# A change to a kernel

A Trainium2 kernel in raw Bass. Each change is traced through the code before it is run; then its result is given, and at the end why.

## The inputs

From the reference program:

~~~python
kernel_name = 'mk_xattn_ffn_d2_seqx_r8_c159d5'
~~~

The reference program's inputs, by name, type and shape:

~~~text
x: float32 [32, 64, 512]
ctx_4096: float32 [32, 64, 512]
mask_BxSxS2_ff1: float32 [32, 64, 64]
mask_1x1xSxS2_ff0: float32 [1, 1, 64, 64]
L0_xattn_wq: float32 [512, 4096]
L0_xattn_wk: float32 [512, 1024]
L0_xattn_wv: float32 [512, 1024]
L0_xattn_wo: float32 [4096, 512]
L0_ffn_qweight_gu: uint32 [64, 2752]
L0_ffn_qzeros_gu: uint32 [4, 344]
L0_ffn_scales_gu: float32 [4, 2752]
L0_ffn_g_idx_gu: int32 [512]
L0_ffn_qweight_down: uint32 [172, 512]
L0_ffn_qzeros_down: uint32 [10, 64]
L0_ffn_scales_down: float32 [10, 512]
L0_ffn_g_idx_down: int32 [1376]
L1_xattn_q_proj_w: float32 [4096, 512]
L1_xattn_k_proj_w: float32 [1024, 512]
L1_xattn_v_proj_w: float32 [1024, 512]
L1_xattn_o_proj_w: float32 [512, 4096]
L1_xattn_q_norm_w: float32 [128]
L1_xattn_k_norm_w: float32 [128]
L1_ffn_Wq: float32 [64, 512]
L1_ffn_Wr: float32 [48, 64]
L1_ffn_aux_keys: float32 [128, 64]
L1_ffn_aux_values: float32 [128, 512]
L1_ffn_Wvd: float32 [32, 512]
L1_ffn_Wvu: float32 [512, 32]
L1_ffn_Wu1: float32 [128, 512]
L1_ffn_bu1: float32 [128]
L1_ffn_Wu2: float32 [1, 128]
L1_ffn_bu2: float32 [1]
L1_ffn_gate_w1: float32 []
L1_ffn_gate_bias: float32 []
L1_ffn_log_rel: float32 [128]
~~~

## The kernel

This version passes the check below. Parts that the changes do not touch are left out, as marked.

~~~python
from contextlib import ExitStack
import numpy as np
import concourse.bass as bass
from concourse import mybir
F32 = mybir.dt.float32
F16 = mybir.dt.float16
BF16 = mybir.dt.bfloat16
U32 = mybir.dt.uint32
I32 = mybir.dt.int32
U8 = mybir.dt.uint8
ALU = mybir.AluOpType
ACTF = mybir.ActivationFunctionType
AX = mybir.AxisListType.X
NB, SQ, D = 32, 64, 512
T = NB * SQ
# ... lines 16 to 18 left out
NC = T // TC
BC = TC // SQ
INTER = 1376
NSLOT, BOT, RDIM, VB = 128, 64, 48, 32
LN_EPS = 1e-5
ISQ = float(1.0 / np.sqrt(np.float32(DH)))
BIG = 1e30
# ... lines 26 to 28 left out
UNITS = [
# ... lines 30 to 33 left out
NU = len(UNITS[0])
# ... lines 35 to 39 left out
    def of(self, key=None, n=1):
        self.count += n
        self.value[key] = self.count
        return self.handle
# ... lines 44 to 51 left out
        self.do, self.real, self.passed = do, real, {}
    def wait_ge(self, signal, key):
        self.wait_count(signal, signal.value[key] if self.real else 0)
# ... lines 55 to 59 left out
def build(nc, din, out):
    ctx = ExitStack()
    with ctx:
# ... lines 63 to 65 left out
        def signal(name):
            s = Signal(ctx.enter_context(nc.semaphore("s_" + name)))
            every.append(s)
            return s
        X = sb("X", [128, T // 128, D], F32)
# ... lines 71 to 76 left out
        CST = sb("CST", [128, 260], F32)
# ... lines 78 to 81 left out
        PB = [ctx.enter_context(nc.psum_tensor(f"PB{i}", [128, 512], F32)) for i in range(8)]
# ... lines 83 to 86 left out
        IDN = CST[:, 0:128]
# ... lines 88 to 90 left out
        def sm(n):
            a = at[0]
            at[0] += n
            assert at[0] <= 960
            return SML[:, a:a + n]
        def words(a, n, dt=F32):
            v = AR[:, a:a + n]
            return v if dt == F32 else v.bitcast(dt)
# ... lines 99 to 144 left out
        def tw(rows, n):
            o = wpos[0]
            wpos[0] += n
            assert wpos[0] <= 4096
            return STG[0:rows, o:o + n]
        WQM = tw(128, 256).rearrange("p (k n) -> p k n", k=4)
        WU1 = tw(128, 512).rearrange("p (k n) -> p k n", k=4)
        AVT = tw(128, 512).rearrange("p (k n) -> p k n", k=4)
        WVD = tw(128, 128).rearrange("p (k n) -> p k n", k=4)
        WRT, AKT = tw(64, 48), tw(64, 128)
        WVU, AV3 = tw(32, 512), tw(128, 512)
# ... lines 156 to 162 stand in the diff
                self.ht = x.rearrange("p (k t) -> p k t", k=4)
                self.qy, self.ug = k[:, 0:512], k[:, 512:1024]
# ... lines 165 to 168 left out
        PLACE = [Place(c) for c in range(NC)]
        LNS, LNM, LNV, LNR, LNC, LNN, LNK = sm(24), sm(8), sm(4), sm(4), sm(4), sm(4), sm(4)
        MXT, SMT, RCT, RSQ, HLF = sm(16), sm(16), sm(16), sm(16), sm(16)
# ... lines 172 to 177 stand in the diff
        SCALED = [("c", c) for c in range(NC)] + [("w", L, g, k) for L in range(2) for g in range(NKV) for k in range(3)] + \
            [("sc", 0), ("sc", 1), ("l1",)]
        PRP = {key: sm(6) for key in SCALED}
# ... lines 181 to 192 left out
        landed = [signal(f"landed{i}") for i in range(8)]
        k_mm, v_mm, q_mm, s_mm, pt_mm, pv_mm, wo_mm, kt_mm, qn_mm, ln_mm = \
            [signal(n) for n in ("k_mm", "v_mm", "q_mm", "s_mm", "pt_mm", "pv_mm", "wo_mm", "kt_mm", "qn_mm", "ln_mm")]
        z_mm, gu_mm, y_mm, t_mm, row_mm, all_mm = [signal(n) for n in ("z_mm", "gu_mm", "y_mm", "t_mm", "row_mm", "all_mm")]
# ... lines 197 to 204 stand in the diff
        at_lo, x_add, ln_eps, ln_x, xt_lo, uq, hf, tab, k_e, k_ms, kt_lo, q_ms, l1_ok, t_dve, fin = \
            [signal(n) for n in ("at_lo", "x_add", "ln_eps", "ln_x", "xt_lo", "uq", "hf", "tab", "k_e", "k_ms", "kt_lo", "q_ms",
                                 "l1_ok", "t_dve", "fin")]
# ... lines 208 to 215 stand in the diff
        def w(L, g, kind):
            return ("w", L, g, kind)
# ... lines 218 to 305 left out
        for c, u in ((0, 27), (1, 29)):
            for v, slot, stage in (
# ... lines 308 to 314 stand in the diff
        plan(1, 30, 9, "t_stats", 2)
        TB_TURN = {0: (2, 3, 1, 6), 1: (2, 3, 1, 6), 2: (6, 7, 6, 7), 3: (6, 7, 6, 7)}
        TB_Q, TB_UP = (1, 1, 1), (2, 2, 6)
# ... lines 318 to 328 stand in the diff
        def plan_f(s, c, slot, *stage):
            SIDE.setdefault(("f", s, c, slot), []).append(stage)
# ... lines 331 to 381 left out
        before = {x: LN_TILES[n - 2] for n, x in enumerate(LN_TILES) if n > 1}
# ... lines 383 to 398 left out
        def sync(sp):
            xv = din["x"].rearrange("(t p) d -> p t d", p=128)
            ov = out.rearrange("(t p) d -> p t d", p=128)
            sp.do.dma_start(CST[:, :], din["const_f"]).then_inc(cst_in.of("cst", 16), 16)
            sp.do.dma_start(SHC[:, :], din["const_u"]).then_inc(sh_in.of("sh", 16), 16)
            held = {}
            for key, areas in LOADS:
                for a in areas:
                    for sig, k in spent(held[a]) if a in held else ():
                        sp.wait_ge(sig, k)
                    held[a] = key
                if key[0] == "x":
                    c = key[1]
                    sp.do.dma_start(X[:, 4 * c:4 * c + 4, :], xv[:, 4 * c:4 * c + 4, :]).then_inc(x_in[c].of(key, 16), 16)
# ... lines 413 to 417 left out
                elif key[0] == "w":
                    _, L, g, kind = key
                    i = areas[0]
                    if key == w(1, 0, 0):
                        sp.wait_ge(pv_mm, (0, NU - 1, 1))
# ... lines 423 to 440 left out
                elif key[0] == "tables":
                    name, n, wd = (("scales_gu", 4, 2752), ("scales_d", 10, 512))[key[1]]
                    sp.do.dma_start(STG[0:n, 0:wd], din[name]).then_inc(landed[0].of(key, 16), 16)
                    name, n, wd, o = (("qzeros_gu", 4, 344, 2752), ("qzeros_d", 10, 64, 512))[key[1]]
                    sp.do.dma_start(STG[0:n, o:o + wd].bitcast(U32), din[name]).then_inc(landed[0].of(key, 16), 16)
# ... lines 446 to 448 left out
                elif key[0] == "gu":
                    s, n = key[1], sum(step_tiles(key[1]))
                    q = AREA[0][:, 0:8 * n].rearrange("p (k f) -> p k f", k=4)
                    for k in range(KT):
                        for j in range(2):
                            sp.do.dma_start(q[:, k, j * n:(j + 1) * n].bitcast(U32),
                                            din["qw_gu"][16 * k:16 * k + 16, j * INTER + 256 * s:j * INTER + 256 * s + n]
                                            .unsqueeze(1).to_broadcast([16, 8, n])).then_inc(landed[0].of(key, 16), 16)
                elif key[0] == "dn":
                    s = key[1]
                    q = AREA[1][:, 0:1024].rearrange("p (j f) -> p j f", j=2)
                    for j, wd in enumerate(step_tiles(s)):
                        sp.do.dma_start(q[0:wd, j, :].bitcast(U32),
                                        din["qw_d"][32 * s + 16 * j:32 * s + 16 * j + wd // 8, :]
                                        .unsqueeze(1).to_broadcast([wd // 8, 8, D])).then_inc(landed[1].of(key, 16), 16)
                elif key[0] == "l1":
                    sp.wait_ge(lo_of(w(1, 0, 2)), (w(1, 0, 2), 3))
# ... lines 466 to 468 left out
                    for half in range(2):
                        sp.do.dma_start(MASK1[64 * half:64 * half + 64, :], din["mask1"]).then_inc(mask1_in.of("mask1", 16), 16)
                else:
                    for dst, src in (
# ... lines 473 to 478 left out
                        (LREL, din["log_rel"].to_broadcast([128, NSLOT])),
                        (BU2, din["bu2"].to_broadcast([128, 1])),
                        (GWT, din["gate_w1"].to_broadcast([128, 1])),
                        (GBT, din["gate_bias"].to_broadcast([128, 1])),
# ... lines 483 to 489 stand in the diff
            emptied = [()] * 8
            def bank(i, *after):
                for sig, key in emptied[i]:
                    pe.wait_ge(sig, key)
                emptied[i] = after
                return PB[i]
# ... lines 496 to 641 left out
            def scale(key, i):
# ... lines 643 to 698 left out
            def down(s, c, t01=(0, 1, 2, 3)):
                tiles, pl, hb = step_tiles(s), place(s), (4 * s + c) % 2
                for j in range(len(tiles)):
                    pe.wait_ge(uq_hi, ("d", s, j))
                    pe.wait_ge(uq_lo, ("d", s, j))
                    pe.wait_ge(h_hi, (s, c, j))
# ... lines 705 to 714 left out
            def tail_setup(part):
                if part == 0:
# ... lines 717 to 724 left out
                    pe.do.transpose(b[0:48, 0:64], WRT, IDN[0:64, 0:64]).then_inc(t_mm.of("wr"), 1)
# ... lines 726 to 771 left out
            def t_lg(c):
                b = bank(TB_LG[c], (t_dve, ("lg", c)))
                pe.wait_ge(t_act, ("u", c))
                for t in range(4):
                    m = pe.do.matmul(b[:, t:t + 1], PLACE[c].ug[:, t * 128:(t + 1) * 128], WU2[:, 0:1], start=True, stop=True)
                m.then_inc(t_mm.of(("lg", c)), 1)
# ... lines 778 to 784 stand in the diff
            def t_mean():
                b = bank(6, (t_dve, "mean"))
                pe.wait_ge(t_act, "log")
# ... lines 788 to 799 stand in the diff
                for k in range(KT):
                    m = pe.do.matmul(b[:, 0:128], WU1[:, k, :], PLACE[3].ht[:, k, tok], start=k == 0, stop=k == 3)
                m.then_inc(t_mm.of(("u", 3, t)), 1)
            def r_q(t):
                b, tok = bank(RB_Q[t], (t_act, ("q", 3, t))), slice(t * 128, (t + 1) * 128)
                pe.wait_ge(t_act, ("ht", 3, t))
                for k in range(KT):
                    m = pe.do.matmul(b[0:64, 0:128], WQM[:, k, :], PLACE[3].ht[:, k, tok], start=k == 0, stop=k == 3)
                m.then_inc(t_mm.of(("q", 3, t)), 1)
            def r_ra(t):
                b, tok = bank(RB_RA[t], (t_dve, ("a", 3, t))), slice(t * 128, (t + 1) * 128)
                pe.wait_ge(t_act, ("q", 3, t))
                pe.do.matmul(b[:, 0:128], PLACE[3].qy[0:64, tok], RKW, start=True, stop=True)
                pe.do.matmul(b[:, 128:256], PLACE[3].qy[0:64, tok], AKT, start=True, stop=True
                             ).then_inc(t_mm.of(("ra", 3, t)), 1)
            def r_lg():
                b = bank(TB_LG[3], (t_dve, ("lg", 3)))
                for t in range(4):
                    pe.wait_ge(t_act, ("u", 3, t))
                    m = pe.do.matmul(b[:, t:t + 1], PLACE[3].ug[:, t * 128:(t + 1) * 128], WU2[:, 0:1], start=True, stop=True)
# ... lines 820 to 826 stand in the diff
                     "t_q": t_q, "t_up": t_up, "t_ra": t_ra, "t_lg": t_lg, "t_turn_w": t_turn_w}
# ... lines 828 to 903 left out
            def last_tail():
                u = NU - 1
                t_out(1, 2)
# ... lines 907 to 919 stand in the diff
                r_ra(0)
                t_turn_tile(3, 3)
                r_up(2)
# ... lines 923 to 945 stand in the diff
            scale(("c", 0), 5)
            scale(w(0, 0, 1), 7)
# ... lines 948 to 992 left out
        def scalar(act):
            copy = ACTF.Copy
            def high(key):
# ... lines 996 to 1010 left out
                if (L, g) == (1, 0):
                    act.wait_ge(wo_mm, (0, NU - 1, 3))
# ... lines 1013 to 1145 left out
            def scale(key, i):
                if key[0] in ("c", "w"):
                    high(key)
            def table_scale(kind, part):
                n, wd, dst = ((4, 2752, SCT), (10, 512, SCD))[kind]
                if part == 3:
# ... lines 1152 to 1154 left out
                    act.do.activation(dst[0:n, :], STG[0:n, 0:wd], copy, scale=inverse(key)[0:n, :]).then_inc(tab_hi.of(kind), 1)
            def unpack_hi(s, k):
# ... lines 1157 to 1159 left out
                if s == 0:
                    act.wait_ge(q_mm, (0, NU - 1, 3))
                elif s == 1:
                    act.wait_ge(wo_mm, (0, NU - 1, 3))
                elif s == 2:
                    act.wait_ge(wo_mm, (0, NU - 1, 3))
                else:
                    act.wait_ge(gu_mm, (s - 2, NC - 1, 1, 1))
                act.do.activation(GUW[pl][0][:, k, 0:2 * n], q, copy).then_inc(uq_hi.of((s, k)), 1)
            def unpack_d(s, j):
# ... lines 1170 to 1172 left out
                if s == 0:
                    act.wait_ge(v_mm, (0, NU - 1, 0))
                elif s <= 2:
                    act.wait_ge(wo_mm, (0, NU - 1, 3))
                else:
                    act.wait_ge(y_mm, (s - 2, NC - 1, 3))
                act.do.activation(DW[pl][0][0:wd, j, :], q, copy).then_inc(uq_hi.of(("d", s, j)), 1)
            def gated(s, c, j):
# ... lines 1181 to 1184 left out
                if i == 0:
                    act.wait_ge(s_mm, (0, NU - 1, 1))
                for key in (("sc", 0), ("factors",)):
                    act.wait_ge(tab, key)
                act.do.activation(SG[j][0:wd, :], PB[2 * j][0:wd, :], ACTF.Silu, scale=power(("sc", 0))[0:wd, :]
                                  ).then_inc(silu_ok.of((s, c, j)), 1)
            def hidden(s, c, j):
# ... lines 1192 to 1195 left out
                elif i == 1:
                    act.wait_ge(pt_mm, (0, NU - 1, 1))
                else:
                    act.wait_ge(q_add, (NU - 1, 1))
                act.do.activation(HB[(4 * s + c) % 2][0][0:wd, j, :], SG[j][0:wd, :], copy).then_inc(h_hi.of((s, c, j)), 1)
            def tail_setup(part):
                if part == 0:
                    act.wait_ge(t_mm, "rk")
                    act.do.activation(RKT, PB[2][0:48, 0:128], copy).then_inc(t_act.of("rk"), 1)
                    act.wait_ge(t_mm, "t1")
                    act.do.activation(T1T, PB[3][0:32, 0:128], copy).then_inc(t_act.of("t1"), 1)
                    act.wait_ge(t_mm, "wr")
                    act.do.activation(WR48, PB[6][0:48, 0:64], copy).then_inc(t_act.of("wr"), 1)
                else:
                    act.wait_ge(t_mm, "av")
                    act.do.activation(AV3, PB[2][:, :], copy).then_inc(t_act.of("av"), 1)
                    act.wait_ge(t_mm, "rkw")
                    act.do.activation(RKW, PB[1][0:64, 0:128], copy).then_inc(t_act.of("rkw"), 1)
# ... lines 1214 to 1222 left out
            def t_q(c):
                act.wait_ge(t_mm, ("q", c))
                act.wait_ge(v_mm, (1, UNIT[1][NKV - 1, c], 1))
                act.do.activation(PLACE[c].qy[0:64, :], PB[TB_Q[c]][0:64, :], copy).then_inc(t_act.of(("q", c)), 1)
            def t_up(c):
# ... lines 1228 to 1235 stand in the diff
            def t_log():
                act.wait_ge(t_dve, ("var", NC - 1))
# ... lines 1238 to 1243 stand in the diff
                act.wait_ge(t_dve, "signs")
                act.do.activation(VAR, GATE, ACTF.Exp, scale=NGW, bias=NGB).then_inc(t_act.of("gate"), 1)
# ... lines 1246 to 1256 stand in the diff
                act.do.activation(PLACE[3].ug[:, tok], PB[RB_UP[t]][:, 0:128], ACTF.Gelu_apprx_tanh, bias=BU1
                                  ).then_inc(t_act.of(("u", 3, t)), 1)
            def r_q(t):
                tok = slice(t * 128, (t + 1) * 128)
                act.wait_ge(t_mm, ("q", 3, t))
# ... lines 1262 to 1269 stand in the diff
                act.wait_ge(t_mm, ("q", 3, t))
                act.do.activation(PLACE[3].w[:, tok], PB[RB_W[t]][:, 0:128], copy).then_inc(t_act.of(("w", 3, t)), 1)
            STAGE = {"scale": scale, "ln_norm": ln_norm, "ln_turn": ln_turn, "sc": table_scale, "unpack_hi": unpack_hi,
                     "unpack_d": unpack_d, "tail_setup": tail_setup, "t_turn": t_turn, "t_q": t_q, "t_up": t_up, "t_exp": t_exp,
# ... lines 1274 to 1352 left out
                weighed(1, u)
            def last_tail():
# ... lines 1355 to 1393 stand in the diff
            ln_norm(0, 0, 0)
            values_0(0)
# ... lines 1396 to 1432 left out
        def vector(dve):
# ... lines 1434 to 1441 left out
            def peak(key, i):
                m = PRP[key][0:1, :]
                dve.wait_ge(row_mm, key)
                dve.do.tensor_reduce(m[:, 1:2], PB[i][0:1, 0:128], AX, ALU.max).then_inc(dv.of(), 1)
                small(m[:, 2:3], m[:, 1:2], 2.0 ** -100, 2.0 ** 100, ALU.max, ALU.min)
                small(m[:, 3:4].bitcast(U32), m[:, 2:3].bitcast(U32), 0x7F800000, None, ALU.bitwise_and, ALU.bypass, peak_ok, key)
            def to_scale(key, i, mul=1.0):
# ... lines 1449 to 1452 left out
                dve.do.reciprocal(m[:, 5:6], m[:, 4:5]).then_inc(scale_ok.of(key), 1)
            scaled = set()
            def scale(key, i):
# ... lines 1456 to 1564 left out
            def soft_max_0(u):
                v = [by_batch(SS[:, pair, :]) for pair in range(2)]
                mx = [MXT[:, pair * BC:(pair + 1) * BC] for pair in range(2)]
# ... lines 1568 to 1579 left out
            def soft_max_1(u):
                v = [by_batch(SS[:, pair, :]) for pair in range(2)]
                mx = [MXT[:, pair * BC:(pair + 1) * BC] for pair in range(2)]
# ... lines 1583 to 1633 left out
            def output(L, u, t):
# ... lines 1635 to 1638 left out
                xs = X[:, 4 * c + t, :]
# ... lines 1640 to 1718 left out
                dve.do.tensor_tensor(q, q.bitcast(U32), PB[iz][:, 0:2 * n], ALU.subtract).then_inc(uq.of((s, k, "sub")), 1)
# ... lines 1720 to 1734 left out
            def hidden(s, c, j):
                wd = step_tiles(s)[j]
                dve.wait_ge(silu_ok, (s, c, j))
# ... lines 1738 to 1740 left out
            def down(s, c, t01=(0, 1, 2, 3)):
                dve.wait_ge(tab, ("factors",))
                for t in t01:
                    xs = X[:, 4 * c + t, :]
# ... lines 1745 to 1749 left out
            def l1_setup(part):
# ... lines 1751 to 1753 left out
                if part == 0:
# ... lines 1755 to 1757 left out
                    dve.do.tensor_reduce(m[:, 0:1], wv, AX, ALU.max, apply_absolute_value=True).then_inc(amax.of(("l1",)), 1)
# ... lines 1759 to 1766 left out
            def t_stats_tile(c, t):
# ... lines 1768 to 1770 left out
                dve.do.bn_stats(LNS[:, 6 * t:6 * t + 6], X[:, 4 * c + t, :]).then_inc(dv.of(), 1)
# ... lines 1772 to 1774 left out
            def t_norm_tile(c, t):
                dve.wait_ge(ln_pow, (3, c, t) if c == NC - 1 else (3, c))
                dve.wait_ge(ln_mm, before[3, c, t])
                if (c, t) != (0, 0) and (c, t) != (0, 1):
                    dve.wait_ge(x_add2, before[3, c, t][1:])
                dve.do.tensor_scalar(LNB[:, t % 2, :], X[:, 4 * c + t, :], LNM[:, 2 * t:2 * t + 1], LNR[:, t:t + 1],
                                     ALU.subtract, ALU.mult).then_inc(ln_x.of((3, c, t)), 1)
# ... lines 1782 to 1791 left out
            def t_ra(c):
# ... lines 1793 to 1801 left out
                dve.do.scalar_tensor_tensor(p.a, PB[TB_A[c]][:, :].rearrange("p (t n) -> p t n", t=4), 0.125, lrel,
                                            ALU.mult, ALU.add).then_inc(t_dve.of(("a", c)), 1)
# ... lines 1804 to 1807 left out
            def t_top(c):
                p, m8 = PLACE[c], M8[:, 32 * (c % 2):32 * (c % 2) + 32]
                dve.wait_ge(t_dve, ("r", c))
                for t in range(4):
# ... lines 1812 to 1841 stand in the diff
            def t_mean():
                dve.wait_ge(t_mm, "mean")
                step(TOT[:, 1:2], PB[6][:, 0:1], 1.0 / T, 1e-6, ALU.mult, ALU.add, "mean")
                dve.wait_ge(t_dve, "mean")
                dve.do.reciprocal(TOT[:, 2:3], TOT[:, 1:2]).then_inc(t_dve.of(), 1)
                dve.wait_ge(t_act, "log")
# ... lines 1848 to 1853 left out
            def one_over(key):
                dve.wait_ge(t_act, key)
                dve.do.tensor_scalar(VAR, VAR, 1e30, 1.0, ALU.min, ALU.add).then_inc(t_dve.of(), 1)
                dve.wait_count(t_dve, t_dve.count)
                dve.do.reciprocal(VAR, VAR).then_inc(t_dve.of((key, "sigmoid")), 1)
                dve.wait_ge(t_dve, (key, "sigmoid"))
            def t_gates():
                one_over("learned")
                dve.wait_ge(t_dve, "gate0")
                dve.do.scalar_tensor_tensor(GATE, VAR, 2.5, GATE, ALU.mult, ALU.add).then_inc(t_dve.of(), 1)
                step(GATE, GATE, 0.0, 5.0, ALU.max, ALU.min)
                step(GATE, GATE, 0.5, 1.0 / 1.5, ALU.subtract, ALU.mult)
                step(GATE, GATE, 0.0, 1.0, ALU.max, ALU.min, "u")
# ... lines 1867 to 1883 stand in the diff
                dve.wait_ge(t_mm, ("u", 3, t))
                dve.wait_ge(t_mm, ("ra", 3, t))
                dve.do.scalar_tensor_tensor(p.r[:, t, :], PB[RB_RA[t]][:, 0:128], float(1.0 / np.sqrt(np.float32(RDIM))), LREL,
                                            ALU.mult, ALU.add).then_inc(t_dve.of(("r", 3, t)), 1)
# ... lines 1888 to 1923 stand in the diff
                        STAGE[name](*a)
# ... lines 1925 to 2017 left out
            def last_tail():
                u = NU - 1
                t_pick(2)
                t_exp(2)
                output(1, u, 0)
                t_stats_tile(3, 0)
# ... lines 2024 to 2030 stand in the diff
                output(1, u, 3)
                t_stats_tile(3, 3)
                t_norm_tile(3, 2)
                t_norm_tile(3, 3)
# ... lines 2035 to 2061 stand in the diff
            dve.do.memset(ROW1, 1.0).then_inc(ones_ok.of("row"), 1)
            dve.do.memset(LNC[:, :], -0.5).then_inc(ones_ok.of("lnc"), 1)
# ... lines 2064 to 2132 left out
        def gpsimd(pool):
# ... lines 2134 to 2151 left out
            def turned_k(u):
# ... lines 2153 to 2158 left out
                pool.do.tensor_tensor(KF, KF, KR, ALU.add).then_inc(k_add.of(u), 1)
            def turned_q(u, h):
                rt = by_batch(RT[h])
                pool.wait_ge(q_rot, (u, h))
                pool.do.tensor_tensor(rt, rt, SINT.unsqueeze(1).to_broadcast([128, BC, SQ]), ALU.mult).then_inc(q_sin.of((u, h)), 1)
            def queries_0(u, h):
                pool.wait_ge(q_sin, (u, h))
                pool.wait_ge(q_cos, (u, h))
                pool.do.tensor_tensor(M1[h], M1[h], RT[h], ALU.add).then_inc(q_add.of((u, h)), 1)
# ... lines 2168 to 2173 left out
            def keys_1(u):
# ... lines 2175 to 2177 left out
                pool.do.tensor_tensor(RSK[:, :], KSS[:, :], HLF[:, 0:4], ALU.pow).then_inc(k_pow.of(u), 1)
                pool.wait_ge(k_pow, u)
                pool.wait_ge(k_e, (u, 1))
                pool.do.tensor_tensor(kf, kf, RSK[:, :].unsqueeze(2).to_broadcast([128, 4, 128]), ALU.mult).then_inc(k_mul.of(u), 1)
            def queries_1(u, h):
                pool.wait_ge(q_sq, (u, h))
                if u > 0:
                    pool.wait_ge(qn_mm, u - 1)
                pool.do.tensor_tensor(head_of(SQL, h), by_batch(M1[h]), head_of(SQH, h), ALU.subtract).then_inc(sql.of((u, h)), 1)
            def norm_q(u):
                pool.wait_ge(q_ms, u)
                pool.do.tensor_tensor(RSQ[:, :], RSQ[:, :], HLF[:, :], ALU.pow).then_inc(q_pow.of(u), 1)
# ... lines 2190 to 2197 left out
            def unpack_hi(s, k):
                n, pl = sum(step_tiles(s)), place(s)
                q = AREA[0][:, 0:8 * n].rearrange("p (k f) -> p k f", k=4)[:, k, :]
                pool.wait_ge(uq_hi, (s, k))
                pool.do.tensor_tensor(GUW[pl][1][:, k, 0:2 * n], q, GUW[pl][0][:, k, 0:2 * n], ALU.subtract
                                      ).then_inc(uq_lo.of((s, k)), 1)
            def unpack_d(s, j):
                wd, pl = step_tiles(s)[j], place(s)
                q = AREA[1][:, 0:1024].rearrange("p (j f) -> p j f", j=2)[0:wd, j, :]
                pool.wait_ge(uq_hi, ("d", s, j))
                pool.do.tensor_tensor(DW[pl][1][0:wd, j, :], q, DW[pl][0][0:wd, j, :], ALU.subtract
                                      ).then_inc(uq_lo.of(("d", s, j)), 1)
            def hidden(s, c, j):
                hb, wd = HB[(4 * s + c) % 2], step_tiles(s)[j]
                pool.wait_ge(h_hi, (s, c, j))
# ... lines 2213 to 2219 left out
            def t_norm_tile(c, t):
                xs = X[:, 4 * c + t, :]
                pool.wait_ge(ln_x, (3, c, t))
                pool.do.tensor_tensor(xs, xs, LNB[:, t % 2, :], ALU.add).then_inc(x_add2.of((c, t)), 1)
# ... lines 2224 to 2234 stand in the diff
                for name, *a in SIDE.get(where, ()):
                    if name in STAGE:
# ... lines 2237 to 2253 left out
            def units(L):
                for u in range(NU - 1):
# ... lines 2256 to 2260 left out
                    if (L, u) == (1, 24):
                        pool.wait_ge(lo_of(w(1, NKV - 1, 2)), (w(1, NKV - 1, 2), 3))
                        pool.do.memset(ALL1, 1.0).then_inc(tail_one.of("ones"), 1)
# ... lines 2264 to 2282 left out
            def last_tail():
# ... lines 2284 to 2286 left out
                t_stats_tile(3, 2)
                t_norm_tile(3, 1)
# ... lines 2289 to 2296 stand in the diff
                turned_q(0, h)
                queries_0(0, h)
# ... lines 2299 to 2374 left out
~~~

## The check

Each version is built for the chip and then run in the instruction-level simulator with its race detector on. The run must end, and the outputs must be finite and agree with the reference within bounds. A version can fail by a data race, a semaphore race, a deadlock, NaN or inf, wrong values, a read of memory that it has not written, or a refusal by the build. The simulator fills memory that was never written with NaN and refuses most reads of bytes that still belong to an earlier tile. The race detector takes semaphore waits and drains, with what follows from them, as order. Queue order serves between TensorE's matmuls and transposes, except in the row-tile case below; on another engine it does not order a compute instruction's write after an earlier compute instruction's read, whatever the distance. It also counts as data races, when nothing orders them, two engines on one PSUM bank and 32-partition quadrant, reads included; two matmuls from different row tiles of one tiling mode into one bank and quadrant; and two Pool instructions in which different Q7 cores both read or both write the same 16 partitions, the cores being counted from each operand's start partition. A wait on an engine's compute instruction covers its earlier compute instructions. Most reads of SBUF or PSUM bytes last written under another tensor's name are refused, padding included.

## Change 1, to the kernel above

~~~diff
--- before.py
+++ after.py
@@ -156,7 +156,7 @@
         T1T, RKT, WR48, RKW = tw(32, 128), tw(48, 128), tw(48, 64), tw(64, 128)
         WU2, BU1, LREL, BU2, GWT, GBT = tw(128, 2), tw(128, 1), tw(128, 128), tw(128, 1), tw(128, 1), tw(128, 1)
         ALL1, NGW, NGB = tw(128, 128), tw(128, 1), tw(128, 1)
-        M8, MX4, SM4, RC4 = tw(128, 64), tw(128, 4), tw(128, 4), tw(128, 4)
+        M8 = tw(128, 64)
         class Place:
             def __init__(self, c):
                 x, k = [b[:, c * 4096:(c + 1) * 4096].bitcast(F32) for b in (XTB, CTB)]
@@ -172,6 +172,7 @@
         KSS, RSK, PWN = sm(4), sm(4), sm(4)
         CH, CY, IDXN = sm(1), sm(1), sm(2)
         VAR, LGT, GATE, TOT = sm(16), sm(16), sm(16), sm(4)
+        NMX, SUMS, RCS, GR = sm(16), sm(16), sm(16), sm(16)
         CO = sm(2 * 2 * NU)
         ECO = sm(2 * 2 * NKV)
         ROW1 = sm(128)
@@ -197,8 +198,8 @@
         w_hi, w_sc, c_hi, k_rot, v_hi, exp_ok, q_rot, q_hi, kt_hi, pt_hi, at_hi, xt_hi = \
             [signal(n) for n in ("w_hi", "w_sc", "c_hi", "k_rot", "v_hi", "exp_ok", "q_rot", "q_hi", "kt_hi", "pt_hi",
                                  "at_hi", "xt_hi")]
-        k_sq, q_sq, tab_hi, uq_hi, silu_ok, h_hi, t_act, x_scaled = \
-            [signal(n) for n in ("k_sq", "q_sq", "tab_hi", "uq_hi", "silu_ok", "h_hi", "t_act", "x_scaled")]
+        k_sq, q_sq, tab_hi, uq_hi, silu_ok, h_hi, t_act, x_out = \
+            [signal(n) for n in ("k_sq", "q_sq", "tab_hi", "uq_hi", "silu_ok", "h_hi", "t_act", "x_out")]
         dv, amax, peak_ok, scale_ok, w_lo, c_lo, mask_ok, co_ok, s_out, s_sub, rcp, k_cos, v_lo, q_cos, q_lo, pt_lo = \
             [signal(n) for n in ("dv", "amax", "peak_ok", "scale_ok", "w_lo", "c_lo", "mask_ok", "co_ok", "s_out", "s_sub", "rcp", "k_cos",
                                  "v_lo", "q_cos", "q_lo", "pt_lo")]
@@ -208,8 +209,8 @@
         ones_ok, w_lop, ln_rs, ln_pow, k_sin, k_add, p_n, q_sin, q_add, tab_z, uq_lo, h_lo = \
             [signal(n) for n in ("ones_ok", "w_lop", "ln_rs", "ln_pow", "k_sin", "k_add", "p_n", "q_sin", "q_add",
                                  "tab_z", "uq_lo", "h_lo")]
-        k_pow, k_mul, sql, q_pow, x_add2, tail_one, x_out = \
-            [signal(n) for n in ("k_pow", "k_mul", "sql", "q_pow", "x_add2", "tail_one", "x_out")]
+        k_pow, k_mul, sql, q_pow, x_add2, tail_one = \
+            [signal(n) for n in ("k_pow", "k_mul", "sql", "q_pow", "x_add2", "tail_one")]
         BY_POOL = {("w", 1, 0, 0), ("w", 1, 0, 1), ("w", 1, 0, 2), ("w", 1, 1, 0), ("w", 1, 1, 1), ("w", 1, 1, 2)}
         def lo_of(key):
             return w_lop if key in BY_POOL else w_lo
@@ -308,7 +309,7 @@
                 (u - 1, 9, ("t_stats", c)), (u, 1, ("t_norm", c, 0)), (u, 3, ("t_turn", c, 0)), (u, 4, ("t_norm", c, 1)),
                 (u, 6, ("t_turn", c, 1)), (u, 8, ("t_q", c)), (u + 1, 1, ("t_up", c)),
                 (u + 1, 3, ("t_ra", c)), (u + 1, 4, ("t_lg", c)), (u + 1, 5, ("t_top", c)), (u + 1, 6, ("t_pick", c)),
-                (u + 1, 7, ("t_exp", c)), (u + 1, 8, ("t_w", c)),
+                (u + 1, 7, ("t_exp", c)),
             ):
                 plan(1, v, slot, *stage)
         plan(1, 30, 5, "t_turn_w", 0)
@@ -318,11 +319,11 @@
         TB_R, TB_A, TB_LG, TB_W = (2, 2, 7), (3, 3, 1), (6, 6, 4, 1), (1, 2, 4)
         TB_OUT = {0: (2, 3, 2, 3), 1: (0, 1, 5, 5), 2: (6, 3, 6, 3), 3: (1, 5, 0, 2)}
         RB_UP, RB_Q, RB_RA, RB_W = (1, 4, 1, 4), (3, 5, 3, 5), (0, 2, 0, 2), (7, 4, 7, 4)
-        BY_TWO = [(c, t) for c in range(3) for t in (0, 2)]
-        BY_DVE = [(c, t) for c in range(3) for t in (1, 3)]
-        OUT_ORDER = []
-        for i in range(6):
-            OUT_ORDER += [BY_DVE[i], BY_TWO[i]]
+        BY_PE = [(0, 0), (0, 2), (1, 0), (1, 2)]
+        BY_DVE = [(c, t) for c in range(3) for t in range(4) if (c, t) not in BY_PE]
+        SUM_BANK = {x: (7, 4)[i % 2] for i, x in enumerate(BY_PE)}
+        DIAG = {x: words(128 * i, 128) for i, x in enumerate(BY_PE)}
+        OUT_ORDER = [(0, 1), (0, 3), (0, 0), (1, 1), (1, 3), (0, 2), (2, 0), (1, 0), (2, 1), (2, 2), (1, 2), (2, 3)]
         OUT_ORDER += [(3, t) for t in range(4)]
         def result(c, t):
             return CTB[:, c * 4096 + 1024 * t:c * 4096 + 1024 * t + 1024].bitcast(F32)
@@ -483,7 +484,7 @@
                     ):
                         sp.do.dma_start(dst, src).then_inc(tail_in.of("tail", 16), 16)
             for c, t in OUT_ORDER:
-                sp.wait_ge(*((x_out, (c, t)) if (c, t) in BY_TWO else (fin, (c, t))))
+                sp.wait_ge(*((x_out, (c, t)) if (c, t) in BY_PE else (fin, (c, t))))
                 sp.do.dma_start(ov[:, 4 * c + t, :], X[:, 4 * c + t, :]).then_inc(out_done.of("out", 16), 16)
             sp.wait_ge(out_done, "out")
         def tensor(pe):
@@ -778,7 +779,7 @@
             def t_turn_w(c):
                 p = PLACE[c]
                 b = bank(TB_W[c], (t_act, ("w", c)))
-                pe.wait_ge(t_dve, ("w", c))
+                pe.wait_ge(t_act, ("exp", c))
                 for t in range(4):
                     m = pe.do.transpose(b[:, t * 128:(t + 1) * 128], p.a[:, t, :], IDN)
                 m.then_inc(t_mm.of(("w", c)), 1)
@@ -788,12 +789,18 @@
                 pe.wait_ge(tail_one, "ones")
                 pe.do.matmul(b[:, 0:1], ALL1, TOT[:, 0:1], start=True, stop=True).then_inc(t_mm.of("mean"), 1)
             def t_out(c, t):
-                taken = (t_act, ("res", c, t)) if c < 3 else (fin, (c, t))
+                taken = (t_act, ("res", c, t)) if c < 2 else (fin, (c, t))
                 b = bank(TB_OUT[c][t], taken)
                 pe.wait_ge(t_act, ("w", c) if c < 3 else ("w", c, t))
                 pe.wait_ge(t_act, "av")
                 pe.do.matmul(b[:, :], PLACE[c].w[:, t * 128:(t + 1) * 128], AV3, start=True, stop=True
                              ).then_inc(t_mm.of(("out", c, t)), 1)
+            def t_sum(c, t):
+                b = bank(SUM_BANK[c, t], (x_out, (c, t)))
+                pe.wait_ge(x_add2, (c, t))
+                pe.do.matmul(b[:, :], IDN, X[:, 4 * c + t, :], start=True, stop=False)
+                pe.wait_ge(t_act, ("diag", c, t))
+                pe.do.matmul(b[:, :], DIAG[c, t], result(c, t), start=False, stop=True).then_inc(t_mm.of(("sum", c, t)), 1)
             def r_up(t):
                 b, tok = bank(RB_UP[t], (t_act, ("u", 3, t))), slice(t * 128, (t + 1) * 128)
                 pe.wait_ge(t_act, ("ht", 3, t))
@@ -820,7 +827,7 @@
                 m.then_inc(t_mm.of(("lg", 3)), 1)
             def r_turn_w(t):
                 b = bank(RB_W[t], (t_act, ("w", 3, t)))
-                pe.wait_ge(t_dve, ("w", 3, t))
+                pe.wait_ge(t_act, ("exp", 3, t))
                 pe.do.transpose(b[:, 0:128], PLACE[3].a[:, t, :], IDN).then_inc(t_mm.of(("w", 3, t)), 1)
             STAGE = {"peak": peak, "scale": scale, "sc": table_scale,
                      "ln_turn": ln_turn, "unpack": unpack, "unpack_d": unpack_d, "tail_setup": tail_setup, "t_turn": t_turn,
@@ -907,13 +914,13 @@
                 output(1, u, 0)
                 output(1, u, 1)
                 t_out(1, 3)
-                t_turn_w(2)
                 output(1, u, 2)
                 t_turn_tile(3, 0)
                 output(1, u, 3)
                 t_turn_tile(3, 1)
                 r_up(0)
                 r_q(0)
+                t_turn_w(2)
                 t_turn_tile(3, 2)
                 r_up(1)
                 r_q(1)
@@ -923,23 +930,27 @@
                 r_q(2)
                 r_ra(1)
                 r_up(3)
+                r_q(3)
+                r_ra(2)
+                r_lg()
+                r_ra(3)
                 t_mean()
-                r_q(3)
-                r_lg()
-                r_ra(2)
                 t_out(2, 0)
-                r_ra(3)
+                t_out(2, 1)
                 r_turn_w(0)
-                t_out(2, 1)
                 r_turn_w(1)
-                t_out(2, 2)
-                t_out(2, 3)
                 t_out(3, 0)
                 t_out(3, 1)
                 r_turn_w(2)
+                t_sum(*BY_PE[0])
+                r_turn_w(3)
+                t_out(2, 2)
+                t_sum(*BY_PE[1])
+                t_out(2, 3)
                 t_out(3, 2)
-                r_turn_w(3)
                 t_out(3, 3)
+                t_sum(*BY_PE[2])
+                t_sum(*BY_PE[3])
             keep_warm(12, 0)
             peak(("c", 0), 4)
             peak(w(0, 0, 1), 6)
@@ -1228,8 +1239,11 @@
                 act.wait_ge(t_mm, ("u", c))
                 act.do.activation(PLACE[c].ug, PB[TB_UP[c]][:, :], ACTF.Gelu_apprx_tanh, bias=BU1).then_inc(t_act.of(("u", c)), 1)
             def t_exp(c):
-                act.wait_ge(t_dve, ("sub", c))
-                act.do.activation(PLACE[c].a, PLACE[c].a, ACTF.Exp).then_inc(t_act.of(("exp", c)), 1)
+                act.wait_ge(t_dve, ("max", c))
+                for t in range(4):
+                    n = 4 * c + t
+                    act.do.activation(PLACE[c].a[:, t, :], PLACE[c].a[:, t, :], ACTF.Exp, bias=NMX[:, n:n + 1],
+                                      accum_out=SUMS[:, n:n + 1]).then_inc(t_act.of(("exp", c)), 1)
             def t_turn_w(c):
                 act.wait_ge(t_mm, ("w", c))
                 act.do.activation(PLACE[c].w, PB[TB_W[c]][:, :], copy).then_inc(t_act.of(("w", c)), 1)
@@ -1238,6 +1252,7 @@
                 act.do.activation(GATE, VAR[:, :], ACTF.Ln, bias=1.0, accum_out=TOT[:, 0:1]).then_inc(t_act.of("log"), 1)
             def t_learned():
                 act.wait_ge(t_dve, ("lg", NC - 1))
+                act.wait_ge(t_act, "log")
                 act.do.activation(VAR, LGT, ACTF.Exp, scale=-1.0).then_inc(t_act.of("learned"), 1)
             def t_gates():
                 act.wait_ge(t_dve, "u")
@@ -1246,11 +1261,14 @@
             def t_out(c, t):
                 act.wait_ge(t_mm, ("out", c, t))
                 act.do.activation(result(c, t), PB[TB_OUT[c][t]][:, :], copy).then_inc(t_act.of(("res", c, t)), 1)
-            def t_scaled(c, t):
-                act.wait_ge(t_dve, "gates")
-                act.wait_ge(t_act, ("res", c, t))
-                act.do.activation(result(c, t), result(c, t), copy, scale=GATE[:, 4 * c + t:4 * c + t + 1]
-                                  ).then_inc(x_scaled.of((c, t)), 1)
+            def t_sum(c, t):
+                n = 4 * c + t
+                act.wait_ge(t_dve, "gr")
+                act.wait_ge(s_mm, (1, NU - 1, 1))
+                act.do.activation(DIAG[c, t], IDN, copy, scale=GR[:, n:n + 1]).then_inc(t_act.of(("diag", c, t)), 1)
+            def t_sum_out(c, t):
+                act.wait_ge(t_mm, ("sum", c, t))
+                act.do.activation(X[:, 4 * c + t, :], PB[SUM_BANK[c, t]][:, :], copy).then_inc(x_out.of((c, t)), 1)
             def r_up(t):
                 tok = slice(t * 128, (t + 1) * 128)
                 act.wait_ge(t_mm, ("u", 3, t))
@@ -1262,8 +1280,9 @@
                 act.wait_ge(v_mm, (1, NU - 1, 1))
                 act.do.activation(PLACE[3].qy[0:64, tok], PB[RB_Q[t]][0:64, 0:128], copy).then_inc(t_act.of(("q", 3, t)), 1)
             def r_exp(t):
-                act.wait_ge(t_dve, ("sub", 3, t))
-                act.do.activation(PLACE[3].a[:, t, :], PLACE[3].a[:, t, :], ACTF.Exp).then_inc(t_act.of(("exp", 3, t)), 1)
+                act.wait_ge(t_dve, ("max", 3, t))
+                act.do.activation(PLACE[3].a[:, t, :], PLACE[3].a[:, t, :], ACTF.Exp, bias=NMX[:, 12 + t:13 + t],
+                                  accum_out=SUMS[:, 12 + t:13 + t]).then_inc(t_act.of(("exp", 3, t)), 1)
             def r_turn_w(t):
                 tok = slice(t * 128, (t + 1) * 128)
                 act.wait_ge(t_mm, ("w", 3, t))
@@ -1355,39 +1374,34 @@
                 t_exp(2)
                 t_out(1, 2)
                 t_out(1, 3)
-                t_turn_w(2)
                 t_turn_tile(3, 0)
                 t_turn_tile(3, 1)
                 r_up(0)
                 r_q(0)
+                t_turn_w(2)
                 t_turn_tile(3, 2)
                 r_up(1)
                 r_q(1)
-                t_log()
                 t_turn_tile(3, 3)
                 r_up(2)
                 r_q(2)
                 r_up(3)
                 r_q(3)
+                t_log()
+                t_learned()
                 r_exp(0)
-                t_out(2, 0)
-                t_learned()
                 r_exp(1)
                 r_turn_w(0)
+                r_turn_w(1)
                 t_gates()
-                t_out(2, 1)
-                r_turn_w(1)
                 r_exp(2)
-                t_out(2, 2)
-                t_scaled(*BY_TWO[0])
                 r_turn_w(2)
-                t_scaled(*BY_TWO[1])
                 r_exp(3)
-                t_out(2, 3)
-                t_scaled(*BY_TWO[2])
+                for c, t in BY_PE:
+                    t_sum(c, t)
                 r_turn_w(3)
-                for c, t in BY_TWO[3:]:
-                    t_scaled(c, t)
+                for c, t in BY_PE:
+                    t_sum_out(c, t)
             high(("c", 0))
             high(w(0, 0, 1))
             turned_k(0)
@@ -1812,30 +1826,23 @@
                     dve.do.max(m8[:, 8 * t:8 * t + 8], p.r[:, t, :]).then_inc(t_dve.of(("top", c, t)), 1)
                 for t in range(4):
                     dve.wait_ge(t_dve, ("top", c, t))
-                    dve.do.match_replace(p.r2[:, t, :], m8[:, 8 * t:8 * t + 8], p.r[:, t, :], -3e38).then_inc(t_dve.of(("cut", c)), 1)
+                    dve.do.match_replace(p.r2[:, t, :], m8[:, 8 * t:8 * t + 8], p.r[:, t, :], BIG).then_inc(t_dve.of(("cut", c)), 1)
             def t_pick(c):
                 p = PLACE[c]
                 dve.wait_ge(t_dve, ("cut", c))
-                dve.do.tensor_tensor(p.s, p.r2, p.r, ALU.is_equal).then_inc(t_dve.of(("rest", c)), 1)
-                dve.wait_ge(t_dve, ("rest", c))
                 dve.wait_ge(t_dve, ("a", c))
-                dve.do.scalar_tensor_tensor(p.a, p.s, -BIG, p.a, ALU.mult, ALU.add).then_inc(t_dve.of(("pick", c)), 1)
+                dve.do.scalar_tensor_tensor(p.a, p.r2, BIG, p.a, ALU.subtract, ALU.add).then_inc(t_dve.of(("pick", c)), 1)
             def t_exp(c):
-                p = PLACE[c]
                 dve.wait_ge(t_dve, ("pick", c))
-                dve.do.tensor_reduce(MX4, p.a, AX, ALU.max).then_inc(t_dve.of(("max", c)), 1)
-                dve.wait_ge(t_dve, ("max", c))
-                dve.do.tensor_tensor(p.a, p.a, MX4.unsqueeze(2).to_broadcast([128, 4, NSLOT]), ALU.subtract
-                                     ).then_inc(t_dve.of(("sub", c)), 1)
-            def t_w(c):
-                p = PLACE[c]
-                dve.wait_ge(t_act, ("exp", c))
-                dve.do.tensor_reduce(SM4, p.a, AX, ALU.add).then_inc(t_dve.of(("sum", c)), 1)
-                dve.wait_ge(t_dve, ("sum", c))
-                dve.do.reciprocal(RC4, SM4).then_inc(t_dve.of(("rec", c)), 1)
-                dve.wait_ge(t_dve, ("rec", c))
-                dve.do.tensor_tensor(p.a, p.a, RC4.unsqueeze(2).to_broadcast([128, 4, NSLOT]), ALU.mult
-                                     ).then_inc(t_dve.of(("w", c)), 1)
+                dve.do.tensor_reduce(NMX[:, 4 * c:4 * c + 4], PLACE[c].a, AX, ALU.max, negate=True).then_inc(t_dve.of(("max", c)), 1)
+            def t_sums():
+                dve.wait_ge(t_act, ("exp", 2))
+                dve.do.reciprocal(RCS[:, 0:12], SUMS[:, 0:12]).then_inc(t_dve.of("rcs"), 1)
+            def r_sums():
+                dve.wait_ge(t_act, ("exp", 3, 3))
+                dve.do.reciprocal(RCS[:, 12:16], SUMS[:, 12:16]).then_inc(t_dve.of(("rcs", 3)), 1)
+                dve.wait_ge(t_dve, ("rcs", 3))
+                dve.do.tensor_tensor(GR[:, 12:16], GATE[:, 12:16], RCS[:, 12:16], ALU.mult).then_inc(t_dve.of(("gr", 3)), 1)
             def step(o, a, s1, s2, op0, op1, key=None):
                 dve.wait_count(t_dve, t_dve.count)
                 dve.do.tensor_scalar(o, a, s1, s2, op0, op1).then_inc(t_dve.of(key), 1)
@@ -1867,17 +1874,20 @@
             def t_gated():
                 one_over("gate")
                 dve.do.scalar_tensor_tensor(GATE, VAR, 0.05, VAR, ALU.is_ge, ALU.mult).then_inc(t_dve.of("gates"), 1)
+                dve.wait_ge(t_dve, "gates")
+                dve.wait_ge(t_dve, "rcs")
+                dve.do.tensor_tensor(GR[:, 0:12], GATE[:, 0:12], RCS[:, 0:12], ALU.mult).then_inc(t_dve.of("gr"), 1)
             def t_out(c, t):
                 xs = X[:, 4 * c + t, :]
-                dve.wait_ge(t_dve, "gates")
-                if c < 3:
+                dve.wait_ge(t_dve, "gr" if c < 3 else ("gr", 3))
+                if c < 2:
                     dve.wait_ge(t_act, ("res", c, t))
                     res = result(c, t)
                 else:
                     dve.wait_ge(t_mm, ("out", c, t))
                     res = PB[TB_OUT[c][t]][:, :]
                 dve.wait_ge(x_add2, (c, t))
-                dve.do.scalar_tensor_tensor(xs, res, GATE[:, 4 * c + t:4 * c + t + 1], xs, ALU.mult, ALU.add
+                dve.do.scalar_tensor_tensor(xs, res, GR[:, 4 * c + t:4 * c + t + 1], xs, ALU.mult, ALU.add
                                             ).then_inc(fin.of((c, t)), 1)
             def r_ra(t):
                 p = PLACE[3]
@@ -1888,36 +1898,24 @@
                 dve.do.scalar_tensor_tensor(p.a[:, t, :], PB[RB_RA[t]][:, 128:256], 0.125, LREL, ALU.mult, ALU.add
                                             ).then_inc(t_dve.of(("a", 3, t)), 1)
             def r_pick(t):
-                p, m8, mx = PLACE[3], M8[:, 32 + 8 * t:40 + 8 * t], MX4[:, t:t + 1]
+                p, m8, mx = PLACE[3], M8[:, 32 + 8 * t:40 + 8 * t], NMX[:, 12 + t:13 + t]
                 dve.wait_ge(t_dve, ("r", 3, t))
                 dve.do.max(m8, p.r[:, t, :]).then_inc(t_dve.of(("top", 3, t)), 1)
                 dve.wait_ge(t_dve, ("top", 3, t))
-                dve.do.match_replace(p.r2[:, t, :], m8, p.r[:, t, :], -3e38).then_inc(t_dve.of(("cut", 3, t)), 1)
+                dve.do.match_replace(p.r2[:, t, :], m8, p.r[:, t, :], BIG).then_inc(t_dve.of(("cut", 3, t)), 1)
                 dve.wait_ge(t_dve, ("cut", 3, t))
-                dve.do.tensor_tensor(p.s[:, t, :], p.r2[:, t, :], p.r[:, t, :], ALU.is_equal).then_inc(t_dve.of(("rest", 3, t)), 1)
-                dve.wait_ge(t_dve, ("rest", 3, t))
                 dve.wait_ge(t_dve, ("a", 3, t))
-                dve.do.scalar_tensor_tensor(p.a[:, t, :], p.s[:, t, :], -BIG, p.a[:, t, :], ALU.mult, ALU.add
+                dve.do.scalar_tensor_tensor(p.a[:, t, :], p.r2[:, t, :], BIG, p.a[:, t, :], ALU.subtract, ALU.add
                                             ).then_inc(t_dve.of(("pick", 3, t)), 1)
                 dve.wait_ge(t_dve, ("pick", 3, t))
-                dve.do.tensor_reduce(mx, p.a[:, t, :], AX, ALU.max).then_inc(t_dve.of(("max", 3, t)), 1)
-                dve.wait_ge(t_dve, ("max", 3, t))
-                dve.do.tensor_scalar(p.a[:, t, :], p.a[:, t, :], mx, None, ALU.subtract).then_inc(t_dve.of(("sub", 3, t)), 1)
-            def r_w(t):
-                p, sm, rc = PLACE[3], SM4[:, t:t + 1], RC4[:, t:t + 1]
-                dve.wait_ge(t_act, ("exp", 3, t))
-                dve.do.tensor_reduce(sm, p.a[:, t, :], AX, ALU.add).then_inc(t_dve.of(("sum", 3, t)), 1)
-                dve.wait_ge(t_dve, ("sum", 3, t))
-                dve.do.reciprocal(rc, sm).then_inc(t_dve.of(("rec", 3, t)), 1)
-                dve.wait_ge(t_dve, ("rec", 3, t))
-                dve.do.tensor_scalar(p.a[:, t, :], p.a[:, t, :], rc, None, ALU.mult).then_inc(t_dve.of(("w", 3, t)), 1)
+                dve.do.tensor_reduce(mx, p.a[:, t, :], AX, ALU.max, negate=True).then_inc(t_dve.of(("max", 3, t)), 1)
             def r_lg():
                 dve.wait_ge(t_mm, ("lg", 3))
                 dve.do.tensor_scalar(LGT[:, 12:16], PB[TB_LG[3]][:, 0:4], BU2, -80.0, ALU.add, ALU.max).then_inc(t_dve.of(("lg", 3)), 1)
             STAGE = {"amax": largest, "peak": peak, "scale": scale, "low": low, "ln_stats": ln_stats, "ln_low": ln_low,
                      "sc": table_scale, "zp": table_zeros, "gi": table_groups, "unpack": unpack, "unpack_d": unpack_d,
                      "l1_setup": l1_setup, "mask": mask, "tail_setup": tail_setup, "t_stats": t_stats, "t_norm": t_norm, "t_q": t_var, "t_ra": t_ra, "t_lg": t_lg,
-                     "t_top": t_top, "t_pick": t_pick, "t_exp": t_exp, "t_w": t_w}
+                     "t_top": t_top, "t_pick": t_pick, "t_exp": t_exp}
             def side(*where):
                 for name, *a in SIDE.get(where, ()):
                     if name in STAGE:
@@ -2024,7 +2022,6 @@
                 output(1, u, 1)
                 t_norm_tile(3, 0)
                 t_stats_tile(3, 1)
-                t_w(2)
                 output(1, u, 2)
                 t_norm_tile(3, 1)
                 t_stats_tile(3, 2)
@@ -2035,27 +2032,29 @@
                 t_var(3)
                 r_ra(0)
                 r_pick(0)
+                t_sums()
                 r_ra(1)
                 r_pick(1)
+                r_lg()
+                r_ra(2)
                 t_mean()
-                r_ra(2)
-                r_lg()
-                r_w(0)
+                t_gates()
                 r_pick(2)
-                t_gates()
-                r_w(1)
+                r_ra(3)
                 t_gated()
-                r_ra(3)
                 r_pick(3)
-                t_out(*BY_DVE[0])
-                r_w(2)
-                t_out(*BY_DVE[1])
-                t_out(*BY_DVE[2])
-                r_w(3)
-                for c, t in BY_DVE[3:]:
-                    t_out(c, t)
-                for t in range(4):
-                    t_out(3, t)
+                for c, t in BY_DVE:
+                    if c < 2:
+                        t_out(c, t)
+                t_out(2, 0)
+                t_out(2, 1)
+                r_sums()
+                t_out(3, 0)
+                t_out(3, 1)
+                t_out(2, 2)
+                t_out(2, 3)
+                t_out(3, 2)
+                t_out(3, 3)
             dve.do.memset(ONEB[:, :], 1.0).then_inc(ones_ok.of("ones"), 1)
             dve.wait_ge(cst_in, "cst")
             dve.do.tensor_scalar(IDB[:, :], IDN, 1.0, None, ALU.mult).then_inc(ones_ok.of("id"), 1)
@@ -2224,11 +2223,6 @@
             def t_norm(c, half):
                 t_norm_tile(c, 2 * half)
                 t_norm_tile(c, 2 * half + 1)
-            def t_out(c, t):
-                xs = X[:, 4 * c + t, :]
-                pool.wait_ge(x_scaled, (c, t))
-                pool.wait_ge(x_add2, (c, t))
-                pool.do.tensor_tensor(xs, xs, result(c, t), ALU.add).then_inc(x_out.of((c, t)), 1)
             STAGE = {"low": low, "ln_stats": ln_stats, "sc": table_scale, "unpack_hi": unpack_hi,
                      "unpack_d": unpack_d, "t_stats": t_stats, "t_norm": t_norm}
             def side(*where):
@@ -2289,8 +2283,6 @@
                 t_stats_tile(3, 3)
                 t_norm_tile(3, 2)
                 t_norm_tile(3, 3)
-                for c, t in BY_TWO:
-                    t_out(c, t)
             ln_stats(0, 0)
             turned_k(0)
             for h in range(4):
~~~

### Trace

1. Hunks in order.
- `M8 = tw(128, 64)` stays; MX4, SM4, RC4 go. NMX, SUMS, RCS, GR take 64 more columns of SML.
- `x_out` moves to the ACT list; `x_scaled` goes.
- `t_w` leaves the plan. BY_TWO becomes BY_PE. BY_DVE, SUM_BANK (7, 4), DIAG in AR columns 0 to 511 and OUT_ORDER are set; sync chooses by BY_PE.
- PE: `t_turn_w` and `r_turn_w` wait for exp; `t_out` for c=2 is freed by `fin`; `t_sum` is new; the tail is reordered.
- ACT: Exp gets bias NMX and accum_out SUMS; `t_learned` gains a wait; `t_sum` and `t_sum_out` are new; the tail is reordered.
- DVE: match_replace writes BIG; the reduce is negated; `t_sums`, `r_sums`, GR are new; `t_w` and `r_w` are removed; the tail is reordered.
- Pool: `t_out` is removed.

2. Space. `assert at[0] <= 960`: growth is 64 columns. Lines 88-90 and 181-192 are left out, so the total cannot be formed. The STG arena shrinks by 12.

3. Is the selection still right? A picked slot has r2 = BIG, so `(r2 - BIG) + a` = a exactly, both constants rounding alike. An unpicked slot gives r - 1e30 = -1e30, plus a. After bias NMX = -max, exp is 0 there and 1 at the maximum, so SUMS is at least 1 and the reciprocal is finite. `negate=True` on the max yields the bias sign that `func(scale * in + bias)` needs.

4. Is normalisation kept? PE transposes unnormalised exp, AV3 multiplies, and GR = GATE * RCS scales each row. Row scaling commutes with the matmul over slots. Columns: c=2, t=3 gives n=11; c=3 gives 12+t. `RCS[:, 0:12]` and `[:, 12:16]` cover all 16.

5. Orders around Exp. ACT waits `("max", c)`, whose reduce waited for `("pick", c)`. The key `("exp", c)` is incremented four times and `of` keeps the last count, so PE's wait covers all four tiles. `t_sums` waits `("exp", 2)`, later on ACT than exp 0 and 1. `r_sums` waits `("exp", 3, 3)`. It reads GATE[12:16] after waiting `("rcs", 3)`, a later t_dve count than "gates". Closed.

6. VAR: does `t_learned` overwrite VAR while Ln reads it? DVE's `r_lg` now precedes `t_mean`, so "lg" no longer implies "log". The new `act.wait_ge(t_act, "log")` orders write after read. `t_gates` writes VAR after "u", which follows DVE's read of VAR in the `2.5` line through the step waits.

7. Banks by PE order after the units: turn(3,0) 6, turn(3,1) 7, r_up0 1, r_q0 3, t_turn_w(2) 4, turn(3,2) 6, r_up1 4, r_q1 5, r_ra0 0, turn(3,3) 7, r_up2 1, r_q2 3, r_ra1 2, r_up3 4, r_q3 5, r_ra2 0, r_lg 1, r_ra3 2, mean 6, out(2,0) 6, out(2,1) 3, w0 7, w1 4, out(3,0) 1, out(3,1) 5, w2 7, sum(0,0) 7, w3 4, out(2,2) 6, sum(0,2) 4, out(2,3) 3, out(3,2) 0, out(3,3) 2, sum(1,0) 7, sum(1,2) 4. Each takes `bank`, which waits for the former reader: out(2,2) for fin(2,0), sum(1,0) for x_out(0,0), sum(0,2) for w 3,3. The readers named match: DVE reads out(2,t) from PSUM and posts `fin`; ACT reads bank 7 or 4 and posts `x_out`. No two engines share a bank unordered.

8. Deadlock? DVE reaches `r_lg` after r_ra1 and r_pick1; PE's `lg` needs only ACT u 3,3, issued before `t_log`. PE's r_ra3 needs bank 2 freed by `("a", 3, 1)`, before DVE's `r_lg`. PE mean needs "log"; ACT's log needs `("var", 3)`, which precedes r_ra(0). ACT `t_learned` needs DVE lg: met. DVE `t_gates` needs "learned": met before any exp. ACT's r_turn_w(0) and (1) need PE mean, out(2,0), out(2,1), w0, w1; bank 6 needs DVE "mean", before `t_gates`. ACT `t_gates` then needs "u": met. DVE r_pick(2) follows; ACT r_turn_w(2) needs PE out(3,0), with bank 1 freed by lg, and out(3,1), with bank 5 freed by q 3,3.

9. The second half: DVE `t_gated` needs ACT "gate", issued before r_exp(2); then pick 3, then r_exp(3). The diags need "gr". PE sum(0,0) needs diag; w3 needs exp 3,3; ACT r_turn_w(3) follows all four diags. PE out(2,2) needs fin(2,0), which DVE reaches after four c<2 outputs whose results exist. ACT sum_out(0,0) needs PE sum(0,0), and PE sum(1,0) needs that. `r_sums` needs only exp 3,3. No cycle.

10. DIAG bytes: does AR 0:512 still have users? Its layout, lines 99 to 144, is left out. The ACT write waits "gr" on DVE, issued after DVE's outputs of the last unit and after r_ra(3), which waited for PE ra 3,3. A wait on an engine's compute instruction covers its earlier compute instructions, so unit work on DVE and PE is ordered, besides `s_mm (1, NU-1, 1)`. Closed as far as printed.

11. The sum: IDN.T @ X with start=True, then DIAG.T @ result with start=False, same whole bank, consecutive on PE. The Trainium skill's PSUM page says the first clears the bits and the second adds. DIAG is symmetric. result(c,t) was written by ACT before the diag that PE awaits. X waits for `x_add2`; ACT overwrites X only after `("sum", c, t)`, so PE has read it.

12. result(c,t) for c<2 overlays Place columns. ACT's copy waits for the out matmul, which waited for w, whose transpose waited for exp and so for DVE's last reads of r, r2 and a. Removing `t_w` removes only DVE accesses; the replacement wait carries the chain. Place's left-out fields likely do not break this for one c.

13. Output: BY_PE has 4 tiles and BY_DVE 8. OUT_ORDER lists the 12 once each, then c=3. `x_out` is incremented by ACT alone and `fin` by DVE alone, so no mixed increments. Pool no longer touches X after `x_add2`.

14. Weighing: no fault follows from the printed lines. The riskiest access is ACT's write of DIAG over AR, closed by `act.wait_ge(t_dve, "gr")` with the s_mm wait. The SML total remains the unseen doubt. The forecast is that the version passes.

Verdict before the run: it passes the check (chance of passing: 84 in 100).

### Result

The version passed the check. It also gave the right result on a Trainium2 chip.

## Why change 1 passed

A near version deadlocked:

~~~text
DeadlockException: Deadlock detected!
simulate(): machine quiescent with 64 timeline(s) still parked — deadlock:
  core 0 I-21514: parked on SemWait { wait: SyncWait { sync_type: semaphore, id: 151, ant_name: Some("s_t_act"), wait_mode: sem_ge_imm, wait_value: Some(53), wait_reg: None }, receive_overhead_ns: 29 }
  core 0 I-25584: parked on SemWait { wait: SyncWait { sync_type: semaphore, id: 130, ant_name: Some("s_t_mm"), wait_mode: sem_ge_imm, wait_value: Some(34), wait_reg: None }, receive_overhead_ns: 8 }
[cut]
~~~

From that version to this one:

~~~diff
--- before.py
+++ after.py
@@ -1253,4 +1253,5 @@
             def t_learned():
                 act.wait_ge(t_dve, ("lg", NC - 1))
+                act.wait_ge(t_act, "log")
                 act.do.activation(VAR, LGT, ACTF.Exp, scale=-1.0).then_inc(t_act.of("learned"), 1)
             def t_gates():
@@ -1378,8 +1379,8 @@
                 r_up(0)
                 r_q(0)
+                t_turn_w(2)
                 t_turn_tile(3, 2)
                 r_up(1)
                 r_q(1)
-                t_turn_w(2)
                 t_turn_tile(3, 3)
                 r_up(2)
~~~

Bank 4 is where this reordering could most easily have locked up. PE issues `t_turn_w(2)`, `t_turn_tile(3, 2)`, `r_up(1)`. `TB_W[2]` is 4 and `RB_UP[1]` is 4, and `bank(TB_W[c], (t_act, ("w", c)))` makes PE's `r_up(1)` wait for ACT's copy of `("w", 2)`. ACT's `r_up(1)` waits for `t_mm ("u", 3, 1)`, which only that PE work posts. So ACT must issue `t_turn_w(2)` before `r_up(1)`, and the passing order does.

The near version issues ACT's `t_turn_w(2)` after `r_up(1)` and `r_q(1)`. PE then waits for the copy, while ACT waits in `r_up(1)` for PE. The message shows one wait on `s_t_act` at 53 and one on `s_t_mm` at 34. These are likely PE's `("w", 2)` wait and ACT's `("u", 3, 1)` wait; the message names neither engine nor key, and part of it is cut.

The deciding rule comes from the code: each engine's waits block its later instructions, and `bank` waits for the former reader.

The other differing line, `act.wait_ge(t_act, "log")`, orders `t_learned`'s write of VAR after Ln's read. It adds only a wait for an earlier ACT instruction, so it cannot cure the cycle. The version without it alone was not run.

The trace in hindsight. The forecast was right. Step 7 decided most of it: it listed `t_turn_w(2) 4` before `r_up1 4` on PE and said that `bank` waits for the former reader. Step 8 never set that bank 4 wait against ACT's order, so its deadlock check passed over the place the near version broke. Step 6 closed the VAR hazard with the right line. Step 2 left the SML total open, and the pass settles that it fits. Step 10 rested on the left-out AR layout, and step 12 on left-out Place fields; the pass shows no fault there.

To carry over. When work is reordered on one engine, pair each reused PSUM bank's next writer with the instruction on the other engine that frees it. Check that this instruction is issued before anything on its engine that waits for that writer's result.
